# A change to a kernel

A Trainium2 kernel in raw Bass. Each change is traced through the code before it is run; then its result is given, and at the end why.

## The inputs

From the reference program:

~~~python
kernel_name = 'mk_seq_postln_d2_jaxref_r8_8b5587'
~~~

The reference program's inputs, by name, type and shape:

~~~text
L0_attn_x: float32 [16, 256, 128]
L0_attn_Wq: float32 [128, 128]
L0_attn_Wk: float32 [128, 128]
L0_attn_Wv: float32 [128, 128]
L0_attn_Eq: float32 [129, 8]
L0_attn_Ek: float32 [129, 8]
L0_attn_Ev: float32 [129, 8]
L0_ffn_Wqkv: float32 [6, 128, 3072]
L0_ffn_q_scale: float32 [6, 64]
L0_ffn_k_scale: float32 [6, 64]
L0_ffn_Wo: float32 [6, 1024, 128]
L0_ffn_ln_g: float32 [6, 128]
L0_ffn_ln_b: float32 [6, 128]
L0_ffn_W1: float32 [6, 128, 682]
L0_ffn_b1: float32 [6, 682]
L0_ffn_W2: float32 [6, 341, 128]
L0_ffn_b2: float32 [6, 128]
L1_attn_Wqkv: float32 [128, 384]
L1_attn_bqkv: float32 [384]
L1_attn_Wout: float32 [128, 128]
L1_attn_bout: float32 [128]
L1_ffn_gate_w: float32 [128, 8]
L1_ffn_w1: float32 [8, 128, 64]
L1_ffn_b1: float32 [8, 64]
L1_ffn_w2: float32 [8, 64, 128]
L1_ffn_b2: float32 [8, 128]
~~~

## The kernel

This version passes the check below. Parts that the changes do not touch are left out, as marked.

~~~python
from contextlib import ExitStack
import numpy as np
import concourse.bass as bass
from concourse import mybir
F32 = mybir.dt.float32
BF16 = mybir.dt.bfloat16
F32R = mybir.dt.float32r
ALU = mybir.AluOpType
ACT = mybir.ActivationFunctionType
AX = mybir.AxisListType
P = 128
B, S, D = 16, 256, 128
# ... lines 13 to 20 left out
NLB = P // LB
NG, GC = 4, P // 4
TABW = NREX - LB + 1
DEPTH, BH, BD, WIN = 6, 16, 64, 32
INNER = BH * BD
# ... lines 26 to 43 left out
    part, channel = p[:, None, None] // GC, p[:, None, None] % GC
# ... lines 45 to 52 left out
    half = np.arange(0, BD, 2, dtype=f)
# ... lines 54 to 81 left out
    for part, order in orders.items():
# ... lines 83 to 88 left out
    first, loop = count["first"], count["loop"]
    assert all(count["last"][r] == loop[r] - first[r] for r in range(banks))
    def fill(part, i, name):
        r, number = at[part][name]
        return r, (0 if part == "first" else i * loop[r] + first[r]) + number + 1
    return fill, lambda n: [n * c for c in loop]
def build_program(nc, T, out):
    ctx = ExitStack()
    with ctx:
        def sb(stack, name, shape, dt=F32):
            return stack.enter_context(nc.sbuf_tensor(name, shape, dt))
        def sem(name):
            return ctx.enter_context(nc.semaphore(name))
        def dram(name, shape):
            return nc.dram_tensor(name, shape, F32, kind="Internal")
        X = sb(ctx, "X", [P, NT, D])
        XR = sb(ctx, "XR", [P, NT, D])
        ident = sb(ctx, "ident", [P, P])
# ... lines 107 to 113 left out
        psum = ctx.enter_context(nc.psum_tensor("psum", [P, 8, 512], F32))
        bank = [psum[:, i, :] for i in range(8)]
# ... lines 116 to 120 left out
        with ExitStack() as st:
# ... lines 122 to 129 left out
            VW, YW = 8 * HD, 1 + 24 * HD
# ... lines 131 to 283 left out
                        def room(name):
                            r, number = ring_fill(part, b, name)
                            pe.wait_ge(ring_free[r], number)
                            return ring[r], ring_full[r]
                        def out_of(name):
                            r, number = ring_fill(part, b, name)
                            pe.wait_ge(ring_free[r], number + 1)
# ... lines 291 to 304 left out
                        def project_v():
                            r, full = room("v")
                            for t in range(LT):
                                last = nc.tensor.matmul(r[:, t * D:(t + 1) * D], xT[:, t * P:(t + 1) * P], wv[:, :],
                                                        start=(t == 0), stop=(t == 1), skip_group_check=True)
                            last.then_inc(full, 1)
# ... lines 311 to 451 left out
                        def take(name):
                            r, number = ring_fill(part, b, name)
                            act.wait_ge(ring_full[r], number)
                            return ring[r], ring_free[r]
# ... lines 456 to 533 left out
                        def take(name):
                            r, number = ring_fill(part, b, name)
                            dve.wait_ge(ring_full[r], number)
                            return ring[r], ring_free[r]
# ... lines 538 to 645 left out
        def layer_norm(tag, residual=None, load=None, keep=None, store=None):
            GT = 8
            with ExitStack() as st:
# ... lines 649 to 658 left out
                with nc.Block() as block:
# ... lines 660 to 670 left out
                    def _(dve):
# ... lines 672 to 689 left out
                        def normalise(n, u):
                            dve.wait_ge(rstd_ok, n + 1)
                            for j in range(GT):
                                t = X[:, bass.ds(n * GT + j, 1), :].rearrange("p a c -> p (a c)")
                                nc.vector.tensor_scalar(t, t, mv[:, u, j, 0:1], rstd[:, u, j:j + 1], ALU.subtract,
                                                        ALU.mult).then_inc(normed, 1)
# ... lines 696 to 716 left out
        with ExitStack() as st:
# ... lines 718 to 720 left out
            wo = sb(st, "b_wo", [P, INNER // P, D])
# ... lines 722 to 734 left out
            rot, qk = sb(st, "b_rot", [P, 2, 16, BD]), sb(st, "b_qk", [P, 2, 16, BD])
            NV, VR = 4, 4 * (BD + 1)
            v = sb(st, "b_v", [P, NV, 2, 4, BD + 1])
            v_win = sb(st, "b_v_win", [P, NV, QB, 4, BD + 1])
            qTs = sb(st, "b_qTs", [P, 4, P])
# ... lines 740 to 742 left out
            prT = sb(st, "b_prT", [P, 4, P])
            rs = sb(st, "b_rs", [P, 8])
            o = sb(st, "b_o", [P, 8, BD])
            oT = sb(st, "b_oT", [P, 4, P])
# ... lines 747 to 753 left out
            c_ld, wa_ld, ln_ld, w1_ld, w2_ld = sem("b_c_ld"), sem("b_wa_ld"), sem("b_ln_ld"), sem("b_w1_ld"), sem("b_w2_ld")
            wo_ld = [sem("b_wo_ld0"), sem("b_wo_ld1")]
# ... lines 756 to 758 left out
            floor_done, rn_done, t_done, rot_done, qk_done = (
                sem("b_floor_done"), sem("b_rn_done"), sem("b_t_done"), sem("b_rot_done"), sem("b_qk_done"))
# ... lines 761 to 769 stand in the diff
# ... lines 770 to 772 left out
            N_WA, N_LN, N_W1, N_W2 = 3, 2, 5, 3
            SEQ = 4
# ... lines 775 to 799 stand in the diff
            PIECES = (1, 0, 2)
            def piece(half, i):
                c = PIECES[i] * INNER + half * (INNER // 2)
                return slice(c, c + INNER // 2)
            with nc.Block() as block:
# ... lines 805 to 821 left out
                def _(dve):
                    for part in (xT_hi, xT_lo):
# ... lines 824 to 830 stand in the diff
            with nc.Block() as block:
                @block.sync
                def _(sp):
                    def load_projections(l):
                        sp.dma_start(wqkv[:, :], wqkv_d[l]).then_inc(wa_ld, 16)
                        for i, name in enumerate(("L0_ffn_q_scale", "L0_ffn_k_scale")):
                            sp.dma_start(qk_gain[:, i, :],
                                         T[name][bass.ds(l, 1), :].broadcast_to((P, BD))).then_inc(wa_ld, 16)
                    def load_wo(l, half):
                        ks = INNER // P // 2
                        rows = bass.ds(half * (INNER // 2), INNER // 2)
                        sp.dma_start(wo[:, half * ks:(half + 1) * ks, :],
                                     wo_d[l][rows, :].rearrange("(k p) c -> p k c", p=P)).then_inc(wo_ld[half], 16)
                    def load_norm(l):
                        for t, name in ((lng, "L0_ffn_ln_g"), (lnb, "L0_ffn_ln_b")):
                            sp.dma_start(t[:, :], T[name][bass.ds(l, 1), :].rearrange("a c -> c a"),
                                         allow_slow_non_contiguous=True).then_inc(ln_ld, 16)
                    def load_w1(l):
                        sp.dma_start(w1[:, :], T["L0_ffn_W1"][l]).then_inc(w1_ld, 16)
                        for part in range(2):
                            b1_d = T["L0_ffn_b1"][l][part * FF:(part + 1) * FF]
                            sp.dma_start(b1[:, 3 * part:3 * part + 2], b1_d[0:256].rearrange("(k p) -> p k", p=P),
                                         allow_slow_non_contiguous=True).then_inc(w1_ld, 16)
                            sp.dma_start(b1[0:FCH[2], 3 * part + 2:3 * part + 3],
                                         b1_d[256:FF].rearrange("(p k) -> p k", k=1),
                                         allow_slow_non_contiguous=True).then_inc(w1_ld, 16)
# ... lines 857 to 861 left out
# ... lines 862 to 868 stand in the diff
# ... lines 869 to 874 left out
                    def one_pass(l, b, x_follows=True, next_wo=False, rest=False, next_ffn=False):
# ... lines 876 to 881 left out
# ... lines 882 to 891 stand in the diff
# ... lines 892 to 930 left out
                def _(pool):
# ... lines 932 to 988 left out
# ... lines 989 to 1010 stand in the diff
                                    qk[:, s % 2, a * 8 + 2 * p:a * 8 + 2 * p + 2, :].rearrange("p h d -> p (h d)"),
                                    ident[:, :])
                            last.then_inc(full, 1)
                    def by_high(r, s, i, new_layer):
                        hg, ts = s % SEQ // 2, slice(s % 2 * P, s % 2 * P + P)
                        if new_layer is not None and s % 2 == 0:
                            pe.wait_ge(w_low, new_layer * 6 + (3 * hg + i + 1))
                        nc.tensor.matmul(r, xT_hi[:, ts], w_hi[:, piece(hg, i)], start=True, stop=False)
                        nc.tensor.matmul(r, xT_hi[:, ts], w_lo[:, piece(hg, i)], start=False, stop=False)
                    def by_low(r, s, i):
                        hg, ts = s % SEQ // 2, slice(s % 2 * P, s % 2 * P + P)
                        return nc.tensor.matmul(r, xT_lo[:, ts], w_hi[:, piece(hg, i)], start=False, stop=True)
                    def project_qk(part, n, s, m, before, new_layer):
# ... lines 1024 to 1029 left out
                        if s % SEQ == 0:
                            pe.wait_ge(lo_done, seq + 1)
# ... lines 1032 to 1053 stand in the diff
                                             start=True, stop=False, skip_group_check=True)
                        for p in range(4):
                            for c in range(QB):
                                for j in range(2):
                                    at, qs = slice(64 * j, 64 * j + 64), slice(WIN * c, WIN * (c + 1))
                                    keys = slice(t * P + WIN * c, t * P + WIN * (c + 2))
                                    last = nc.tensor.matmul(bank[3 + j][qs, p * 2 * WIN:(p + 1) * 2 * WIN],
# ... lines 1061 to 1099 stand in the diff
                                         start=True, stop=False, skip_group_check=True)
                        nc.tensor.matmul(r3[:, 1:2, half:D], shift_over[:, :], X[:, bass.ds(b * LT, 1), half:D],
# ... lines 1102 to 1109 left out
                    def through_w1(c0, c1):
                        for j, c in enumerate((c0, c1)):
                            w, k = FCH[c % 3], (c // 3) * FF + P * (c % 3)
# ... lines 1113 to 1119 stand in the diff
                        pe.wait_ge(gel_done, 3 * f + 2)
                        through_w1(5, 2)
                    def first_values(f):
                        pe.wait_ge(hid_done, 3 * f + 1)
                        through_w1(0, 1)
                    def ffn_output(f):
                        pe.wait_ge(hid_done, 3 * f + 3)
                        for t in range(LT):
                            for c in range(3):
                                w = FCH[c] + (c == 2)
                                last = nc.tensor.matmul(ffn_rows[:, t, :],
                                                        hid[0:w, c, t * P:(t + 1) * P], w2[0:w, c, :],
# ... lines 1132 to 1138 stand in the diff
                        for j in SLOTS[part]:
                            m = n * SEQ + j + 1
                            if part == "first" and j == -SEQ:
                                turn_x(0)
# ... lines 1143 to 1193 stand in the diff
                    one_pass("loop", DEPTH - 1, B - 2, x_follows=False)
# ... lines 1195 to 1212 stand in the diff
                            nc.scalar.copy(w_hi[:, piece(half, i)], wqkv[:, piece(half, i)]).then_inc(w_high, 1)
                    def turned_x(seq):
                        act.wait_ge(x_full, seq + 2)
# ... lines 1216 to 1227 stand in the diff
                            act.wait_ge(ss_done, m - 1)
# ... lines 1229 to 1248 stand in the diff
                        nc.scalar.activation(p2, p2, ACT.Exp).then_inc(exp_done, 1)
# ... lines 1250 to 1253 left out
                    def gated(f, c):
                        act.wait_ge(h_full, 3 * f + (1, 1, 2)[c])
# ... lines 1256 to 1262 stand in the diff
                        for j in SLOTS[part]:
                            m = n * SEQ + j + 1
                            if part == "first" and j == -SEQ:
                                turned_x(0)
                            if ok(j + 1):
                                exps(j + 1, m + 1)
# ... lines 1269 to 1284 stand in the diff
                                gated(f, 2)
                            if j % SEQ == SEQ - 1 and x_follows:
# ... lines 1287 to 1289 left out
                    high_parts(0, 0)
# ... lines 1291 to 1308 stand in the diff
                    one_pass("end", DEPTH - 1, B - 1, x_follows=False)
                    f = DEPTH * B - 1
                    turned_xn(f)
                    for c in range(3):
# ... lines 1313 to 1323 stand in the diff
                        g2 = lambda c: qk_gain[:, None, :, c].broadcast_to((P, LT, 2, BD if c == slice(0, BD) else BD // 2))
                        nc.vector.tensor_tensor(cosg[:, :, :, :], cos0[:, :, :, :], g2(slice(0, BD)), ALU.mult).then_inc(gains, 2)
# ... lines 1326 to 1335 stand in the diff
                        nc.vector.tensor_tensor(xT_lo[0:64, 0:S], r[0:64, 0:S], xT_hi[0:64, 0:S].bitcast(F32),
# ... lines 1337 to 1340 left out
                    def rotate(part, s, m):
# ... lines 1342 to 1351 left out
                        nc.vector.tensor_tensor(t24[:, :, :, hi], x4[:, :, :, lo], tab(sing, hi, BD // 2),
                                                ALU.mult).then_inc(t_done, 1)
                        if two_back:
                            dve.wait_ge(rn_done, m - 2)
                        nc.vector.tensor_reduce(ss[:, t, :], sq[:, :].rearrange("p (h d) -> p h d", d=BD), AX.X,
                                                ALU.add).then_inc(ss_done, 1)
# ... lines 1358 to 1365 left out
                    def less_maxima(s, m):
                        dve.wait_ge(mo_done, m)
# ... lines 1368 to 1382 stand in the diff
                            dve.wait_ge(rs_done, 2 * (m - 1) + half + 1)
# ... lines 1384 to 1392 stand in the diff
# ... lines 1393 to 1399 left out
                    def scale_x(f):
                        dve.wait_ge(rstd_done, f + 1)
# ... lines 1402 to 1408 stand in the diff
                        nc.vector.scalar_tensor_tensor(out=hid[0:w, c, :], in0=ffn_bank[0:w, at:at + S],
                                                       scalar=b1[0:w, c:c + 1], in1=gel[0:w, c, :], op0=ALU.add,
                                                       op1=ALU.mult).then_inc(hid_done, 1)
                    def ffn_residual(f, b):
# ... lines 1413 to 1419 stand in the diff
                        for j in SLOTS[part]:
                            m = n * SEQ + j + 1
                            if part == "first" and j == -SEQ:
# ... lines 1423 to 1450 stand in the diff
                    def before(b, k):
                        return (b - k) % B if isinstance(b, int) else b - k
# ... lines 1453 to 1460 stand in the diff
                        one_pass("loop", l, B - 2)
# ... lines 1462 to 1469 stand in the diff
                    one_pass("end", DEPTH - 1, B - 1, x_follows=False)
# ... lines 1471 to 1479 left out
        with ExitStack() as st:
# ... lines 1481 to 1498 left out
            oT = sb(st, "c_oT", [P, P])
# ... lines 1500 to 1581 left out
                        def room(name):
                            _, number = misc_fill(part, b, name)
                            pe.wait_ge(misc_free, number)
                            return misc
                        def out_of(name):
                            _, number = misc_fill(part, b, name)
                            pe.wait_ge(misc_free, number + 1)
# ... lines 1589 to 1659 left out
                        def turn_outputs(tile):
                            pe.wait_ge(o_ok, b * 4 + tile + 1)
                            r = room(("oT", tile))
                            nc.tensor.transpose(r[:, 0:P], o[:, :, :].rearrange("p h d -> p (h d)"),
                                                ident[:, :]).then_inc(misc_full, 1)
                        def project_out(tile):
                            out_of(("oT", tile))
# ... lines 1667 to 1706 left out
                        def take(name):
                            _, number = misc_fill(part, b, name)
                            act.wait_ge(misc_full, number)
# ... lines 1710 to 1761 left out
                        def take(name):
                            _, number = misc_fill(part, b, name)
                            dve.wait_ge(misc_full, number)
# ... lines 1765 to 1803 left out
                        def turned_outputs(tile):
                            take(("oT", tile))
                            nc.vector.tensor_copy(oT[:, :], misc[:, 0:P]).then_inc(misc_free, 1)
                        def residual(tile):
                            take(("w", tile))
                            xt = X[:, bass.ds(b * 2 * LT + tile, 1), :].rearrange("p a c -> p (a c)")
                            nc.vector.tensor_tensor(xt, misc[:, 0:D], xt, ALU.add).then_inc(misc_free, 1)
# ... lines 1811 to 2021 left out
                    def residual(n, q):
                        dve.wait_ge(o_full, n + 1)
                        xt = X[:, bass.ds(n * LT, LT), :].rearrange("p a c -> p (a c)")
                        nc.vector.tensor_tensor(xt, o_b[q][:, 0:LT * D], xt, ALU.add).then_inc(o_out, 1)
# ... lines 2026 to 2057 left out
~~~

## The check

Each version is built for the chip and then run in the instruction-level simulator with its race detector on. The run must end, and the outputs must be finite and agree with the reference within bounds. A version can fail by a data race, a semaphore race, a deadlock, NaN or inf, wrong values, a read of memory that it has not written, or a refusal by the build. The simulator fills memory that was never written with NaN and refuses most reads of bytes that still belong to an earlier tile.

## Change 1, to the kernel above

~~~diff
--- before.py
+++ after.py
@@ -761,9 +761,12 @@
             sc_full, mo_done, sub_done, exp_done = (sem("b_sc_full"), sem("b_mo_done"), sem("b_sub_done"),
                                                     sem("b_exp_done"))
             v_done, win_ld = sem("b_v_done"), [sem(f"b_win_ld{i}") for i in range(NV)]
-            rs_done, o_done, pv_done = sem("b_rs_done"), sem("b_o_done"), sem("b_pv_done")
-            ring_full = [sem(f"b_ring_full{i}") for i in range(3)]
-            ring_free = [sem(f"b_ring_free{i}") for i in range(3)]
+            rs_done, o_done = sem("b_rs_done"), [sem("b_o_done0"), sem("b_o_done1")]
+            q_full, k_full, v_full, oT_full, p_full, w_full = (
+                sem("b_q_full"), sem("b_k_full"), sem("b_v_full"), sem("b_oT_full"), sem("b_p_full"), sem("b_w_full"))
+            pv_full = [sem("b_pv_full0"), sem("b_pv_full1")]
+            q_out, k_out, oT_out, p_out, x_added = (
+                sem("b_q_out"), sem("b_k_out"), sem("b_oT_out"), sem("b_p_out"), sem("b_x_added"))
             x_ffn, st_done, mv_done, var_done, rstd_done, xn_done, xnT_done = (
                 sem("b_x_ffn"), sem("b_st_done"), sem("b_mv_done"), sem("b_var_done"), sem("b_rstd_done"),
                 sem("b_xn_done"), sem("b_xnT_done"))
@@ -775,25 +778,6 @@
             SLOTS = {"first": range(-SEQ, 0), "loop": range(SEQ), "end": range(SEQ)}
             def valid(part, step):
                 return {"first": step >= 0, "loop": True, "end": step < SEQ}[part]
-            def slot_fills(part, j):
-                fills = [("q", j + 2), ("k", j + 2), ("v", j + 4), ("oT", j), ("p", j + 1), ("w", j), ("o0", j + 1),
-                         ("o1", j + 1)]
-                return [f if valid(part, f[1]) else None for f in fills]
-            NR, SKIP = 3, (0, 5)
-            ring_at = {part: {} for part in SLOTS}
-            ring_count = {part: [0] * NR for part in SLOTS}
-            for part in SLOTS:
-                for j in SLOTS[part]:
-                    fills = slot_fills(part, j)
-                    for i, f in enumerate(fills):
-                        if f is not None:
-                            r = ((j % SEQ) * len(fills) + i + ((j % SEQ, i) >= SKIP)) % NR
-                            ring_at[part][f] = (r, ring_count[part][r])
-                            ring_count[part][r] += 1
-            RF, RL = ring_count["first"], ring_count["loop"]
-            def ring_fill(part, n, name):
-                i, number = ring_at[part][name]
-                return i, (0 if part == "first" else n * RL[i] + RF[i]) + (number + 1)
             WIN_DMAS = (8, 10)
             def windows_loaded(engine, s, seqs):
                 engine.wait_ge(win_ld[s % NV], seqs * (16 * WIN_DMAS[s % 2]))
@@ -824,7 +808,7 @@
                         nc.vector.memset(part[64:128, 0:1].bitcast(F32), 0.0)
                     dve.wait_ge(c_ld, 96)
                     nc.vector.tensor_copy(masks_bf[:, :, :], masks0[:, :, :])
-            ring = [bank[i] for i in (2, 5, 6)]
+            bank_a, bank_b, bank_c = bank[2], bank[5], bank[6]
             scored = psum[:, 3:5, 0:8 * WIN]
             ffn_bank = bank[7]
             ffn_rows = ffn_bank[:, 0:S].rearrange("p (t c) -> p t c", t=LT)
@@ -862,7 +846,7 @@
                     def windows(n, s):
                         m = n * SEQ + s + 1
                         sp.wait_ge(v_done, m)
-                        sp.wait_ge(pv_done, m)
+                        sp.wait_ge(pv_full[1], m)
                         for j in range(2):
                             rows = slice(64 * j, 64 * j + WIN), slice(64 * j + WIN, 64 * j + 2 * WIN)
                             if s % 2:
@@ -882,10 +866,10 @@
                         for s in range(SEQ):
                             windows(n + 1, s)
                             if next_wo and s == 1:
-                                sp.wait_ge(pv_done, n * SEQ + NV + 3)
+                                sp.wait_ge(pv_full[1], n * SEQ + NV + 3)
                                 load_wo(l + 1, 0)
                             if rest and s == 0:
-                                sp.wait_ge(pv_done, n * SEQ + NV + 1)
+                                sp.wait_ge(pv_full[1], n * SEQ + NV + 1)
                                 load_wo(l, 1)
                             if next_ffn and s == 0:
                                 sp.wait_ge(x_ffn, n + (B - 1))
@@ -989,22 +973,17 @@
                     deviations(DEPTH * B - 1)
                 @block.tensor
                 def _(pe):
-                    def room(part, n, name):
-                        i, number = ring_fill(part, n, name)
-                        pe.wait_ge(ring_free[i], number)
-                        return ring[i], ring_full[i]
-                    def out_of(part, n, name):
-                        i, number = ring_fill(part, n, name)
-                        pe.wait_ge(ring_free[i], number + 1)
                     def turn_x(seq):
                         pe.wait_ge(x_copied, 16 * (seq + 1))
                         for t in range(LT):
                             last = nc.tensor.transpose(bank[0][:, t * P:(t + 1) * P], xcur[:, t, :], ident[:, :])
                         last.then_inc(x_full, 1)
-                    def turn_qk(part, n, s, m):
-                        pe.wait_ge(qk_done, m)
-                        for a, name in enumerate("qk"):
-                            r, full = room(part, n, (name, s))
+                    def turn_qk(s, m):
+                        for a, (r, full) in enumerate(((bank_a, q_full), (bank_b, k_full))):
+                            if m > 2 if isinstance(m, int) else True:
+                                pe.wait_ge(o_done[a], m - 2)
+                            if a == 0:
+                                pe.wait_ge(qk_done, m)
                             for p in range(4):
                                 last = nc.tensor.transpose(
                                     r[:, p * P:(p + 1) * P],
@@ -1032,22 +1011,33 @@
                         by_low(bank[1], s, 0)
                         by_high(bank[0], s, 1, new_layer)
                         by_low(bank[0], s, 1).then_inc(qk_full, 1)
-                    def project_v(part, n, s, new_layer):
-                        r, full = room(part, n, ("v", s))
-                        by_high(r, s, 2, new_layer)
-                        by_low(r, s, 2).then_inc(full, 1)
-                    def turn_probs(part, n, s, m):
+                    def project_v(s, m, new_layer):
+                        if m > 5 if isinstance(m, int) else True:
+                            pe.wait_ge(x_added, m - 5)
+                        by_high(bank_c, s, 2, new_layer)
+                        by_low(bank_c, s, 2).then_inc(v_full, 1)
+                    def turn_outputs(m, queries):
+                        if queries:
+                            pe.wait_ge(q_out, m + 2)
+                        pe.wait_ge(o_done[1], m)
+                        for p in range(4):
+                            last = nc.tensor.transpose(
+                                bank_a[:, p * P:(p + 1) * P],
+                                o[:, 2 * p:2 * p + 2, :].rearrange("p h d -> p (h d)"), ident[:, :])
+                        last.then_inc(oT_full, 1)
+                    def turn_probs(s, m, keys):
+                        if keys:
+                            pe.wait_ge(k_out, m + 1)
                         pe.wait_ge(exp_done, m)
-                        r, full = room(part, n, ("p", s))
                         for p in range(4):
-                            last = nc.tensor.transpose(r[:, p * P:(p + 1) * P],
+                            last = nc.tensor.transpose(bank_b[:, p * P:(p + 1) * P],
                                                        pr[:, s % 2, p, :, :].rearrange("p a j -> p (a j)"),
                                                        ident[:, :])
-                        last.then_inc(full, 1)
-                    def scores(part, n, s):
+                        last.then_inc(p_full, 1)
+                    def scores(s, m):
                         t = s % 2
-                        out_of(part, n, ("q", s))
-                        out_of(part, n, ("k", s))
+                        pe.wait_ge(q_out, m)
+                        pe.wait_ge(k_out, m)
                         for j in range(2):
                             nc.tensor.matmul(bank[3 + j][:, 0:8 * WIN].rearrange("p (h j) -> p h j", h=4),
                                              ident_bf[:, :], masks_bf[:, t:t + 1, :].broadcast_to((P, 4, 2 * WIN)),
@@ -1061,39 +1051,31 @@
                                                             qTs[at, p, qs], kT[at, p, keys],
                                                             start=False, stop=(p == 3), skip_group_check=True)
                         last.then_inc(sc_full, 1)
-                    def outputs_wait(part, n, s):
-                        out_of(part, n, ("p", s))
+                    def through_wo(s, m, values, new_wo):
+                        if new_wo is not None and s % 2 == 0:
+                            pe.wait_ge(wo_ld[s // 2], 16 * (new_wo + 1))
+                        if values:
+                            pe.wait_ge(v_done, m + 4)
+                        pe.wait_ge(oT_out, m)
+                        for p in range(4):
+                            last = nc.tensor.matmul(bank_c[:, 0:D], oT[:, p, :], wo[:, 4 * (s % SEQ // 2) + p, :],
+                                                    start=(p == 0), stop=(p == 3))
+                        last.then_inc(w_full, 1)
+                    def outputs_wait(n, s, m):
+                        pe.wait_ge(p_out, m)
                         windows_loaded(pe, s, n + s // SEQ + 1)
-                        return [room(part, n, (f"o{j}", s)) for j in range(2)]
-                    def outputs(s, r):
+                    def outputs(s):
                         for p in range(4):
                             for c in range(QB):
-                                for j in range(2):
+                                for j, r in enumerate((bank_a, bank_b)):
                                     at, qs = slice(64 * j, 64 * j + 64), slice(WIN * c, WIN * (c + 1))
-                                    last = nc.tensor.matmul(r[j][0][qs, p * (BD + 1):(p + 1) * (BD + 1)],
+                                    last = nc.tensor.matmul(r[qs, p * (BD + 1):(p + 1) * (BD + 1)],
                                                             prT[at, p, qs], v_win[at, s % NV, c, p, :],
                                                             start=(p == 0), stop=(p == 3), skip_group_check=True)
                                     if p == 3 and c == QB - 1:
-                                        last.then_inc(r[j][1], 1)
-                    def turn_outputs(part, n, s, m):
-                        pe.wait_ge(o_done, 2 * m)
-                        r, full = room(part, n, ("oT", s))
-                        for p in range(4):
-                            last = nc.tensor.transpose(
-                                r[:, p * P:(p + 1) * P],
-                                o[:, 2 * p:2 * p + 2, :].rearrange("p h d -> p (h d)"), ident[:, :])
-                        last.then_inc(full, 1)
-                    def through_wo(part, n, s, new_wo):
-                        if new_wo is not None and s % 2 == 0:
-                            pe.wait_ge(wo_ld[s // 2], 16 * (new_wo + 1))
-                        out_of(part, n, ("oT", s))
-                        r, full = room(part, n, ("w", s))
-                        for p in range(4):
-                            last = nc.tensor.matmul(r[:, 0:D], oT[:, p, :], wo[:, 4 * (s % SEQ // 2) + p, :],
-                                                    start=(p == 0), stop=(p == 3))
-                        last.then_inc(full, 1)
-                    def shift_x(part, f, b):
-                        out_of(part, f, ("w", SEQ - 1))
+                                        last.then_inc(pv_full[j], 1)
+                    def shift_x(f, b):
+                        pe.wait_ge(x_added, f * SEQ + SEQ)
                         pe.wait_ge(x_ffn, f + B)
                         r3, half = ffn_rows, D // 2
                         nc.tensor.matmul(r3[:, :, half:D], shift_in[:, :], X[:, bass.ds(b * LT, LT), half:D],
@@ -1113,7 +1095,9 @@
                             last = nc.tensor.matmul(ffn_bank[0:w, j * S:(j + 1) * S], w1[:, k:k + w], xnT[:, :],
                                                     start=(j == 0), stop=(j == 1), skip_group_check=True)
                         last.then_inc(h_full, 1)
-                    def first_gates(f):
+                    def first_gates(f, new_ffn):
+                        if new_ffn is not None:
+                            pe.wait_ge(w1_ld, (new_ffn + 1) * (16 * N_W1))
                         pe.wait_ge(xnT_done, f + 1)
                         through_w1(3, 4)
                     def last_gate_and_value(f):
@@ -1132,7 +1116,8 @@
                                                         start=(t == 0 and c == 0), stop=(t == 1 and c == 2),
                                                         skip_group_check=True)
                         last.then_inc(y_full, 1)
-                    def one_pass(part, l, b, x_follows=True, ffn=True, output=True, new_layer=None, new_wo=None):
+                    def one_pass(part, l, b, x_follows=True, ffn=True, output=True, new_layer=None, new_wo=None,
+                                 new_ffn=None):
                         ok = lambda step: valid(part, step)
                         n = l * B + b
                         f = n - 1
@@ -1143,51 +1128,48 @@
                             if ok(j + 4):
                                 project_qk(part, n, j + 4, m + 4, ok(j + 3), new_layer)
                             if ok(j + 2):
-                                turn_qk(part, n, j + 2, m + 2)
+                                turn_qk(j + 2, m + 2)
                             if ok(j + 4):
-                                project_v(part, n, j + 4, new_layer)
+                                project_v(j + 4, m + 4, new_layer)
                             if j == 0 and output:
                                 ffn_output(n - 2)
                             if j == 2 and ffn:
-                                first_gates(f)
+                                first_gates(f, new_ffn)
                             if ok(j):
-                                turn_outputs(part, n, j, m)
+                                turn_outputs(m, ok(j + 2))
                             if ok(j + 1):
-                                turn_probs(part, n, j + 1, m + 1)
+                                turn_probs(j + 1, m + 1, ok(j + 2))
                             if ok(j + 2):
-                                scores(part, n, j + 2)
-                            if j == 2 and ffn:
-                                last_gate_and_value(f)
-                            if ok(j + 1):
-                                r = outputs_wait(part, n, j + 1)
-                            if ok(j):
-                                through_wo(part, n, j, new_wo)
+                                scores(j + 2, m + 2)
                             if j % SEQ == SEQ - 1 and x_follows:
                                 pe.wait_ge(t_done, m + 4)
                                 turn_x(n + (j + 5) // SEQ)
+                            if j == 2 and ffn:
+                                last_gate_and_value(f)
+                            if j == 3 and ffn:
+                                first_values(f)
+                            if ok(j):
+                                through_wo(j, m, ok(j + 4), new_wo)
                             if ok(j + 1):
-                                outputs(j + 1, r)
+                                outputs_wait(n, j + 1, m + 1)
+                                outputs(j + 1)
                             if j == 0 and ffn:
-                                shift_x("loop", f, before(b))
+                                shift_x(f, before(b))
                             if j == 1 and ffn:
                                 turn_xn(f)
-                            if j == 3 and ffn:
-                                first_values(f)
                     def before(b):
                         return (b - 1) % B if isinstance(b, int) else b - 1
                     one_pass("first", 0, 0, ffn=False, output=False, new_layer=0)
                     one_pass("loop", 0, 0, ffn=False, output=False, new_wo=0)
-                    pe.wait_ge(w1_ld, 16 * N_W1)
+                    one_pass("loop", 0, 1, output=False, new_ffn=0)
                     pe.wait_ge(w2_ld, 16 * N_W2)
-                    one_pass("loop", 0, 1, output=False)
                     with pe.Fori(0, DEPTH - 1) as l:
                         with pe.Fori(2, B - 2) as b:
                             one_pass("loop", l, b)
                         one_pass("loop", l, B - 2)
                         one_pass("loop", l, B - 1, new_layer=l + 1)
                         one_pass("loop", l + 1, 0, new_wo=l + 1)
-                        pe.wait_ge(w1_ld, (l + 2) * (16 * N_W1))
-                        one_pass("loop", l + 1, 1)
+                        one_pass("loop", l + 1, 1, new_ffn=l + 1)
                         pe.wait_ge(w2_ld, (l + 2) * (16 * N_W2))
                     with pe.Fori(2, B - 2) as b:
                         one_pass("loop", DEPTH - 1, b)
@@ -1195,18 +1177,14 @@
                     one_pass("end", DEPTH - 1, B - 1, x_follows=False)
                     f = DEPTH * B - 1
                     ffn_output(f - 1)
-                    shift_x("end", f, B - 1)
+                    shift_x(f, B - 1)
                     turn_xn(f)
-                    first_gates(f)
+                    first_gates(f, None)
                     last_gate_and_value(f)
                     first_values(f)
                     ffn_output(f)
                 @block.scalar
                 def _(act):
-                    def take(part, n, name):
-                        i, number = ring_fill(part, n, name)
-                        act.wait_ge(ring_full[i], number)
-                        return ring[i], ring_free[i]
                     def high_parts(l, half):
                         act.wait_ge(wa_ld, (l + 1) * (16 * N_WA))
                         for i in range(3):
@@ -1216,12 +1194,12 @@
                         r = bank[0]
                         nc.scalar.copy(xT_hi[0:64, 0:S], r[0:64, 0:S])
                         nc.scalar.copy(xT_hi[64:128, 1:S], r[64:128, 0:S - 1]).then_inc(hi_done, 1)
-                    def turned_qk(part, n, s):
-                        r, free = take(part, n, ("q", s))
-                        nc.scalar.copy(qTs[:, :, :], r.rearrange("p (a i) -> p a i", a=4)).then_inc(free, 1)
-                        r, free = take(part, n, ("k", s))
+                    def turned_qk(s, m):
+                        act.wait_ge(q_full, m)
+                        nc.scalar.copy(qTs[:, :, :], bank_a.rearrange("p (a i) -> p a i", a=4)).then_inc(q_out, 1)
+                        act.wait_ge(k_full, m)
                         nc.scalar.copy(kT[:, :, WIN + s % 2 * P:WIN + s % 2 * P + P],
-                                       r.rearrange("p (a i) -> p a i", a=4)).then_inc(free, 1)
+                                       bank_b.rearrange("p (a i) -> p a i", a=4)).then_inc(k_out, 1)
                     def squares(m, before):
                         act.wait_ge(qk_full, m)
                         if before:
@@ -1229,20 +1207,18 @@
                         nc.scalar.activation(sq[:, :], psum[:, 0:2, :].rearrange("p a c -> p (a c)"),
                                              ACT.Square).then_inc(sq_done, 1)
                     def values(part, n, s, m):
-                        r, free = take(part, n, ("v", s))
+                        act.wait_ge(v_full, m)
                         if valid(part, s - NV):
                             for used in (s, s + 1) if s % 2 == 0 else (s,):
                                 windows_loaded(act, used, n + s // SEQ)
                         nc.scalar.copy(v[:, s % NV, :, :, 0:BD],
-                                       r.rearrange("p (a j d) -> p j a d", a=4, j=2)).then_inc(v_done, 1)
-                        act.wait_ge(v_done, m)
-                        act.sem_inc(free, 1)
-                    def turned_probs(part, n, s):
-                        r, free = take(part, n, ("p", s))
-                        nc.scalar.copy(prT[:, :, :], r.rearrange("p (a i) -> p a i", a=4)).then_inc(free, 1)
-                    def turned_outputs(part, n, s):
-                        r, free = take(part, n, ("oT", s))
-                        nc.scalar.copy(oT[:, :, :], r.rearrange("p (a i) -> p a i", a=4)).then_inc(free, 1)
+                                       bank_c.rearrange("p (a j d) -> p j a d", a=4, j=2)).then_inc(v_done, 1)
+                    def turned_probs(m):
+                        act.wait_ge(p_full, m)
+                        nc.scalar.copy(prT[:, :, :], bank_b.rearrange("p (a i) -> p a i", a=4)).then_inc(p_out, 1)
+                    def turned_outputs(m):
+                        act.wait_ge(oT_full, m)
+                        nc.scalar.copy(oT[:, :, :], bank_a.rearrange("p (a i) -> p a i", a=4)).then_inc(oT_out, 1)
                     def exps(s, m):
                         act.wait_ge(sub_done, m)
                         p2 = pr[:, s % 2, :, :, :].rearrange("p a j k -> p (a j k)")
@@ -1256,7 +1232,7 @@
                         w = FCH[c]
                         nc.scalar.activation(gel[0:w, c, :], ffn_bank[0:w, c % 2 * S:c % 2 * S + S], ACT.Gelu,
                                              bias=b1[0:w, 3 + c:4 + c]).then_inc(gel_done, 1)
-                    def one_pass(part, l, b, x_follows=True, ffn=True, last_front=False):
+                    def one_pass(part, l, b, x_follows=True, ffn=True, last_front=False, new_ffn=None):
                         ok = lambda step: valid(part, step)
                         n = l * B + b
                         f = n - 1
@@ -1269,16 +1245,20 @@
                             if ok(j + 4):
                                 squares(m + 4, before=ok(j + 3))
                             if ok(j + 2):
-                                turned_qk(part, n, j + 2)
+                                turned_qk(j + 2, m + 2)
                             if ok(j + 4):
                                 values(part, n, j + 4, m + 4)
+                            if j == 2 and new_ffn is not None:
+                                act.wait_ge(w1_ld, (new_ffn + 1) * (16 * N_W1))
                             if j == 2 and ffn:
                                 gated(f, 0)
                                 gated(f, 1)
                             if ok(j):
-                                turned_outputs(part, n, j)
+                                turned_outputs(m)
                             if ok(j + 1):
-                                turned_probs(part, n, j + 1)
+                                turned_probs(m + 1)
+                            if j == 1 and new_ffn is not None:
+                                act.wait_ge(ln_ld, (new_ffn + 1) * (16 * N_LN))
                             if j == 1 and ffn:
                                 turned_xn(f)
                             if j == 2 and ffn:
@@ -1291,18 +1271,14 @@
                     high_parts(0, 1)
                     one_pass("first", 0, 0, ffn=False)
                     one_pass("loop", 0, 0, ffn=False)
-                    act.wait_ge(ln_ld, 16 * N_LN)
-                    act.wait_ge(w1_ld, 16 * N_W1)
-                    one_pass("loop", 0, 1)
+                    one_pass("loop", 0, 1, new_ffn=0)
                     with act.Fori(0, DEPTH - 1) as l:
                         with act.Fori(2, B - 2) as b:
                             one_pass("loop", l, b)
                         one_pass("loop", l, B - 2, last_front=True)
                         one_pass("loop", l, B - 1)
                         one_pass("loop", l + 1, 0)
-                        act.wait_ge(ln_ld, (l + 2) * (16 * N_LN))
-                        act.wait_ge(w1_ld, (l + 2) * (16 * N_W1))
-                        one_pass("loop", l + 1, 1)
+                        one_pass("loop", l + 1, 1, new_ffn=l + 1)
                     with act.Fori(2, B - 2) as b:
                         one_pass("loop", DEPTH - 1, b)
                     one_pass("loop", DEPTH - 1, B - 2, x_follows=False)
@@ -1313,11 +1289,9 @@
                         gated(f, c)
                 @block.vector
                 def _(dve):
-                    for free in ring_free:
-                        dve.sem_inc(free, 1)
                     dve.sem_inc(x_full, 1)
                     dve.sem_inc(x_ffn, B)
-                    dve.sem_inc(pv_done, NV)
+                    dve.sem_inc(pv_full[1], NV)
                     lo, hi = slice(0, BD // 2), slice(BD // 2, BD)
                     def layer_gains(l):
                         dve.wait_ge(wa_ld, (l + 1) * (16 * N_WA))
@@ -1326,10 +1300,6 @@
                         nc.vector.tensor_tensor(sing[:, :, :, lo], sin0[:, :, :, lo], g2(hi), ALU.mult).then_inc(gains, 2)
                         nc.vector.tensor_tensor(sing[:, :, :, hi], sin0[:, :, :, hi], g2(lo), ALU.mult).then_inc(gains, 2)
                         dve.wait_ge(gains, l * 6 + 6)
-                    def take(part, n, name):
-                        i, number = ring_fill(part, n, name)
-                        dve.wait_ge(ring_full[i], number)
-                        return ring[i], ring_free[i]
                     def rest_of_x(seq):
                         dve.wait_ge(hi_done, seq + 1)
                         r = bank[0]
@@ -1368,15 +1338,13 @@
                         nc.vector.tensor_tensor(pr[:, s % 2, :, :, :].rearrange("p h a j -> p a h j"), by_head,
                                                 m_own[:, :, :, None].broadcast_to((P, 2, 4, 2 * WIN)),
                                                 ALU.subtract).then_inc(sub_done, 1)
-                    def residual(part, n, b, s):
-                        r, free = take(part, n, ("w", s))
+                    def residual(b, s, m):
+                        dve.wait_ge(w_full, m)
                         xt = X[:, bass.ds(b * LT + s % 2, 1), :].rearrange("p a c -> p (a c)")
-                        nc.vector.tensor_tensor(xt, r[:, 0:D], xt, ALU.add).then_inc(free, 1)
-                    def normalise(part, n, s, m):
-                        for half in range(2):
-                            r, free = take(part, n, (f"o{half}", s))
-                            if half:
-                                dve.sem_inc(pv_done, 1)
+                        nc.vector.tensor_tensor(xt, bank_c[:, 0:D], xt, ALU.add).then_inc(x_added, 1)
+                    def normalise(m):
+                        for half, r in enumerate((bank_a, bank_b)):
+                            dve.wait_ge(pv_full[half], m + NV * half)
                             r4 = r[:, 0:4 * (BD + 1)].rearrange("p (h d) -> p h d", h=4)
                             hs = slice(4 * half, 4 * half + 4)
                             nc.vector.reciprocal(rs[:, hs], r4[:, :, BD]).then_inc(rs_done, 1)
@@ -1384,9 +1352,7 @@
                             nc.vector.tensor_tensor(o[:, :, :].rearrange("p (q a) d -> p a q d", a=2)[:, half, :, :],
                                                     r4[:, :, 0:BD],
                                                     rs[:, hs, None].broadcast_to((P, 4, BD)),
-                                                    ALU.mult).then_inc(o_done, 1)
-                            dve.wait_ge(o_done, 2 * (m - 1) + half + 1)
-                            dve.sem_inc(free, 1)
+                                                    ALU.mult).then_inc(o_done[half], 1)
                     def statistics(f):
                         dve.wait_ge(shifted, f + 1)
                         nc.vector.memset(pause[:, :], 0.0)
@@ -1402,7 +1368,9 @@
                         for t in range(LT):
                             nc.vector.tensor_scalar(xn[:, t, :], ffn_rows[:, t, :], mv[:, t, 0:1],
                                                     frstd[:, t:t + 1], ALU.subtract, ALU.mult).then_inc(xn_done, 1)
-                    def gated(f, c):
+                    def gated(f, c, new_ffn=None):
+                        if new_ffn is not None:
+                            dve.wait_ge(w1_ld, (new_ffn + 1) * (16 * N_W1))
                         dve.wait_ge(gel_done, 3 * f + 3)
                         dve.wait_ge(h_full, 3 * f + (3, 3, 2)[c])
                         w, at = FCH[c], (0, S, S)[c]
@@ -1413,7 +1381,7 @@
                         dve.wait_ge(y_full, f + 1)
                         xt = X[:, bass.ds(b * LT, LT), :]
                         nc.vector.tensor_tensor(xt, ffn_rows, xt, ALU.add).then_inc(x_ffn, 1)
-                    def one_pass(part, l, b, x_follows=True, ffn=True, output=True):
+                    def one_pass(part, l, b, x_follows=True, ffn=True, output=True, new_ffn=None):
                         ok = lambda step: valid(part, step)
                         n = l * B + b
                         f = n - 1
@@ -1423,28 +1391,27 @@
                                 rest_of_x(0)
                             if ok(j + 4):
                                 rotate(part, j + 4, m + 4)
-                            if j == 0 and output:
-                                ffn_residual(n - 2, before(b, 2))
-                            if j == 1 and ffn:
-                                scale_x(f)
-                            if j == 3 and ffn:
-                                gated(f, 2)
-                            if ok(j):
-                                residual(part, n, b, j)
-                            if j % SEQ == SEQ - 1 and x_follows:
-                                rest_of_x(n + (j + 5) // SEQ)
                             if ok(j + 2):
                                 maxima(m + 2)
                             if ok(j + 4):
                                 floor_squares(j + 4, m + 4)
                             if ok(j + 2):
                                 less_maxima(j + 2, m + 2)
+                            if j == 0 and output:
+                                ffn_residual(n - 2, before(b, 2))
+                            if j == 1 and ffn:
+                                scale_x(f)
+                            if ok(j):
+                                residual(b, j, m)
+                            if j % SEQ == SEQ - 1 and x_follows:
+                                rest_of_x(n + (j + 5) // SEQ)
+                            if ok(j + 1):
+                                normalise(m + 1)
                             if j == 0 and ffn:
                                 statistics(f)
-                            if ok(j + 1):
-                                normalise(part, n, j + 1, m + 1)
-                            if j == 0 and ffn:
                                 moments(f)
+                            if j == 2 and ffn:
+                                gated(f, 2, new_ffn)
                             if j == 3 and ffn:
                                 gated(f, 0)
                                 gated(f, 1)
@@ -1453,8 +1420,7 @@
                     layer_gains(0)
                     one_pass("first", 0, 0, ffn=False, output=False)
                     one_pass("loop", 0, 0, ffn=False, output=False)
-                    dve.wait_ge(w1_ld, 16 * N_W1)
-                    one_pass("loop", 0, 1, output=False)
+                    one_pass("loop", 0, 1, output=False, new_ffn=0)
                     with dve.Fori(0, DEPTH - 1) as l:
                         with dve.Fori(2, B - 2) as b:
                             one_pass("loop", l, b)
@@ -1462,8 +1428,7 @@
                         layer_gains(l + 1)
                         one_pass("loop", l, B - 1)
                         one_pass("loop", l + 1, 0)
-                        dve.wait_ge(w1_ld, (l + 2) * (16 * N_W1))
-                        one_pass("loop", l + 1, 1)
+                        one_pass("loop", l + 1, 1, new_ffn=l + 1)
                     with dve.Fori(2, B - 2) as b:
                         one_pass("loop", DEPTH - 1, b)
                     one_pass("loop", DEPTH - 1, B - 2, x_follows=False)
~~~

### Trace

1. The hunks in order.
- Semaphores: `ring_full`, `ring_free` and `pv_done` go. In come `q_full`, `k_full`, `v_full`, `oT_full`, `p_full`, `w_full`, `pv_full[2]`, `q_out`, `k_out`, `oT_out`, `p_out`, `x_added` and `o_done[2]`.
- The ring tables go. `bank_a`, `bank_b`, `bank_c` are PSUM banks 2, 5, 6.
- SP waits on `pv_full[1]` for `v_win` and `wo` reloads.
- PE: q, oT and half 0 outputs use bank 2. k, probabilities and half 1 outputs use bank 5. v and the wo product use bank 6. `turn_x` and `first_values` move ahead of `through_wo`.
- ACT: copies use the new counters, and the `v_done` self-wait goes.
- DVE: `residual` and `normalise` use the new counters, and several calls are reordered.
- `w1_ld` and `ln_ld` waits move into the passes.

2. Bank 2, steady state, m=10. `turn_qk(12)` waits `o_done[0]` >= 10, so output half 0 of step 10 has been read. `turn_outputs(10)` waits `q_out` >= 12 before overwriting q. `through_wo(10)` waits `oT_out` >= 10 before `outputs(11)` overwrites oT. The three tenants are separated.
In the first part, `turn_qk` for 1 and 2 skips `o_done`. `scores(1)` waits `q_out` >= 1 before q(2) is written, and `scores(2)` waits `q_out` >= 2 before `outputs(1)`. This closes.

3. Bank 5. k(12) waits `o_done[1]` >= 10. `turn_probs(11)` waits `k_out` >= 12, and `outputs(11)` waits `p_out` >= 11. For k(2), `scores(1)` has already waited `k_out` >= 1. Closed by those waits.

4. `o`, `rs` and `prT`. `normalise(m+1)` waits `pv_full[0]` >= m+1, which PE raises after the oT transposes of step m. Matmuls complete in program order by the Trainium skill's TensorE page, so overwriting `o` is ordered. Transposes wait on `o_done[1]`. Its producer follows the half 0 multiply in the VectorE FIFO, with an `rs_done` wait between. `prT` for m+1 is written after `p_full` m+1, which follows `outputs(m)`.

5. Does `pv_full[1]` mix increments ambiguously? DVE adds NV=4. PE's first increment needs windows from SP, and SP first waits for that same semaphore. The initial addition therefore precedes PE's increment. DVE waits for m+4 on half 1, which counts step m. Slot reuse waits for 4+(m-4)=m, which is the last read of that `v_win` slot.
For `wo` half 0, count 4n+3 comes from outputs issued after `through_wo(4n+2)`. For half 1, count 4n+1 follows `through_wo(4n)`. Both reloads stay ordered.

6. Bank 6, steady state. `project_v(14)` in slot m=10 waits `x_added` >= 9, so w(9) has been consumed. `through_wo(10)` waits `v_done` >= 14, so v(14) has been consumed. At slot m=1, v(5) skips `x_added`. PE had waited `p_out` >= 1 in the previous slot, and ACT performs `turned_probs(1)` after `values(4)`, so v(4) was read.
At the end part `values` is false and no `project_v` runs. `turn_outputs(m)` waits `o_done[1]` >= m, and `normalise(m)` follows `residual(m-1)` on DVE. The last w tenant is also protected.

7. Bank 6, first trips. Does anything free v(1) before v(2) arrives?
- Slot j=-4: m+4=1. PE writes bank 6 and raises `v_full` to 1. ACT executes `squares(1)`, then `values(1)`, which reads bank 6.
- Slot j=-3: m+4=2. PE runs `project_qk(2)`, then `project_v(s=1, m=2)`. The guard `if m > 5` is false, so no `x_added` wait exists. `by_high(bank_c, ...)` starts at once. Its `w_low` wait is skipped because s%2 is 1.
- `turn_qk`, `turn_probs`, `scores`, `through_wo` and `outputs_wait` are all invalid in that slot.
The removed `room(part, n, ("v", s))` was the wait for a free bank. No printed replacement names `v_done` there.

8. Can order arrive indirectly? ACT issues `squares(1)` before `values(1)`, so a wait on `sq_done` proves nothing about the later copy. DVE rotation reads banks 0 and 1 and does not depend on `values(1)`. `squares(2)` follows `values(1)`, but PE's v(2) does not wait for `squares(2)`. Part of `project_qk`, lines 1024 to 1029, is left out. No printed line supplies the missing edge.

9. The gap repeats. In slot -2, `project_v(3)` comes before `scores(1)` waits `q_out`, so `values(2)` is not covered. In slot -1, PE has seen `q_out` >= 1, after `values(2)` but before `values(3)` in ACT order. `project_v(4)` can therefore meet the read of v(3). The `w_low` waits at s=2 refer to weight conversion started by `high_parts` before the first pass.
The PSUM page says a TensorE write and another engine's read in one bank and quadrant must be semaphore-separated. Here all 128 partitions of bank 6 are involved.

10. Remaining order. DVE reaches `maxima(m+2)` after PE can issue `scores(m+2)`. `normalise(m)` and `residual(m-1)` belong to the previous slot, so PE's new waits form no cycle. At j=2, `gated(f, 2)` needs PE's last gate and ACT's third Gelu, both issued in slot 2. `first_values` then waits its `hid_done`.
The moved weight waits precede the `b1` and `w1` uses at j=2, and the `ln_ld` wait precedes `turned_xn` at j=1. New operands remain fp32 PSUM reads on ACT or DVE.

11. The steady schedule and tail close, but priming has unordered bank 6 write/read pairs from step 2. Data would often be consumed in time, so wrong values rank below a reported race. The forecast is a data race on bank 6 in the first part, with the omitted `project_qk` lines the main uncertainty.

Verdict before the run: it fails with a data race (chance of passing: 35 in 100).

### Result

The version failed with a data race.

~~~text
PsumBankConflict: PSUM bank conflict (core 0): PE WRITE(psum) and the earlier Activation READ(psum) both use PSUM bank 6, partitions 0-31, and nothing orders them: the earlier instruction is Activation instruction #969 and engine PE is only synchronized with Activation instructions through #968.
Prior Instruction I-9061 : ACT TensorCopy wait:S[b_v_full]>=1 out=[dt.float32@b_v_set:[[2080, 128], [65, 8], [1, 64]]] in=[dt.float32@psum_set+3072:[[4096, 128], [64, 2], [128, 4], [1, 64]]]  update:S[b_v_done]++1
Current Instruction I-3986 :  PE Matmult out=[dt.float32@psum_set+3072:[[4096, 128], [1, 512]]] in=[dt.float32r@b_w_hi_set+2048:[[3072, 128], [1, 512]], dt.float32r@b_xT_hi_set+128:[[256, 128], [1, 128]]] start_tensor_calc=True stop_tensor_calc=False tile_size=(128, 128) tile_position=(0, 0) 
~~~

## Trying a fix

Step 7 found it: the PE write to bank 6 is v(2), the earlier Activation #969 the v(1) copy after `b_v_full` >= 1; PE is ordered only through #968. Refills 2 to 5 skip `x_added`, so each needs `v_done` of the preceding step.

~~~diff
--- before.py
+++ after.py
@@ -1015,4 +1015,6 @@
                         if m > 5 if isinstance(m, int) else True:
                             pe.wait_ge(x_added, m - 5)
+                        elif m > 1:
+                            pe.wait_ge(v_done, m - 1)
                         by_high(bank_c, s, 2, new_layer)
                         by_low(bank_c, s, 2).then_inc(v_full, 1)
~~~

For m = 2 to 5 PE now waits for the copy of step m - 1 before it overwrites bank 6. Each such copy comes from an earlier slot and needs nothing that PE issues after the wait, so no cycle appears. ACT alone raises `v_done`, in order. From m = 6 `x_added` holds. The remaining risk is another ordering that the first race hid, chiefly around the moved FFN calls. Chance of passing: 83 in 100.

The patched version passed the check.

The run confirms the cure: for m = 2 to 4 the new wait orders PE's write behind the previous `values` copy; the patched version was not run on a chip. In the cause, "each needs" is false of refill 5: `p_out` >= 1 already covers v(4), as step 6 finds, so that wait is redundant.

## Why change 1 failed

The deciding rule, from the message and the Trainium skill's PSUM page, is that accesses by two engines to one bank and quadrant must be ordered. Before the change, `room(part, n, ("v", s))` on PE supplied that order, because ACT freed the bank only after `act.wait_ge(v_done, m)`. The page reports a hardware error and wrong data for overlapping accesses, so a chip is exposed too. Whether the timing there would make the two overlap was not tried.

The trace in hindsight. Step 7 decided it: it names the pair that the message reports. The result settles the doubt of steps 8 and 11 about the left-out `project_qk` lines: they do not order PE behind the copy of v(1).

Step 9's further pairs, v(3) against the read of v(2) and v(4) against the read of v(3), were not reached in the failing version, since the simulator stopped earlier. The patched version waits `v_done` for both, so its pass does not show whether either would have been reported. Step 2's closure of q(2) holds by `scores`, which already waits `q_out` >= 1. Step 6's tail argument rests on VectorE order, which the message does not test; the patched version passes with that tail unchanged.

To carry over. When a ring's free-count is replaced by fixed banks and a wait that the first trips skip, trace each of those trips. Find what orders each write behind the previous tenant's read, directly or through other waits, as `p_out` does for v(5).
